# A change to a kernel

A Trainium2 kernel in Tile for eight cores. Each change is traced through the code before it is run; then its result is given, and at the end why.

## The inputs

From the reference program:

~~~python
kernel_name = 'mk_adj_ffn_d1_adj_r2_529861'
~~~

The reference program's inputs, by name, type and shape, before any split over the cores:

~~~text
x: bfloat16 [4096, 128]
adj: bfloat16 [4096, 4096]
L0_gnn_h0: bfloat16 [4096, 128]
L0_gnn_a: bfloat16 [256, 1]
L0_gnn_temp: bfloat16 [5]
L0_ffn_W_in: bfloat16 [128, 644]
L0_ffn_conv_w: bfloat16 [384, 4]
L0_ffn_conv_b: bfloat16 [384]
L0_ffn_dt_bias: bfloat16 [4]
L0_ffn_A_log: bfloat16 [4]
L0_ffn_D: bfloat16 [4]
L0_ffn_norm_w: bfloat16 [256]
L0_ffn_W_out: bfloat16 [256, 128]
L0_ffn_W_lin: bfloat16 [128, 128]
L0_ffn_b_lin: bfloat16 [128]
~~~

## The kernel

This version passes the check below.

~~~python
from concourse import mybir
import concourse.bass as bass
from concourse.replica_groups import get_cc_xor_peer_info
BF = mybir.dt.bfloat16
F32 = mybir.dt.float32
I32 = mybir.dt.int32
AF = mybir.ActivationFunctionType
OP = mybir.AluOpType
AX = mybir.AxisListType
GROUPS = [list(range(8))]
ALL = ("core_a", "core_b", "hbm")
KN = 8
TAIL = 4
SAFE = 8.0
FMAX = 33.0
W = 130
def input_shard_spec():
    return {
        "x": (ALL, None),
        "adj": (ALL, None),
        "L0_gnn_h0": (ALL, None),
    }
def bc(ap, axis, n):
    ap = ap.unsqueeze(axis)
    shape = list(ap.shape)
    shape[axis] = n
    return ap.broadcast_to(shape)
def kernel(tc, ins, outs):
    nc = tc.nc
    V, S, G, T = nc.vector, nc.scalar, nc.gpsimd, nc.tensor
    x_d, adj_d, h0_d = ins["x"][:, :], ins["adj"][:, :], ins["L0_gnn_h0"][:, :]
    a_d, temp_d = ins["L0_gnn_a"][:, :], ins["L0_gnn_temp"][:]
    out_d = outs[0][:, :]
    with tc.sbuf_pool(name="c", bufs=1) as cp, tc.sbuf_pool(name="w", bufs=2) as wp, \
            tc.psum_pool(name="ps", bufs=1) as pp, tc.manual_schedule():
        tiles = {}
        def sb(shape, dt, name):
            if name not in tiles:
                tiles[name] = cp.tile(shape, dt, name=name)
            return tiles[name]
        def ps(shape, dt, tag):
            return pp.tile(shape, dt, name=tag, tag=tag, bufs=2 if tag in ("sm", "tp") else 1)
        pid = V.partition_id()
        x_own = sb([128, 4, 128], BF, "x_own")
        nc.sync.dma_start(out=x_own[:], in_=x_d.rearrange("(t p) f -> p t f", p=128))
        a_sb = sb([128, 2], BF, "a_sb")
        nc.sync.dma_start(out=a_sb[:], in_=a_d.rearrange("(c p) o -> p (c o)", p=128))
        adjN = sb([128, 4, KN * 128], BF, "adjN")
        for hf in range(2):
            cols = slice(hf * KN * 64, (hf + 1) * KN * 64)
            nc.sync.dma_start(out=adjN[:, :, cols], in_=adj_d[:, cols].rearrange("(t p) c -> p t c", p=128))
        rows = sb([1, 16], BF, "rows")
        def row(lo, hi):
            return rows[0:1, lo:hi]
        nc.sync.dma_start(out=row(4, 9), in_=temp_d.unsqueeze(0))
        eps = sb([128, 1], F32, "eps")
        V.memset(eps[:], 1e-5)
        dummy = sb([128, 8], F32, "dummy")
        S.activation(dummy[:, 0:1], eps[:], AF.Abs_reciprocal_sqrt)
        ident = sb([128, 128], BF, "ident")
        V.memset(ident[:], 0.0)
        G.affine_select(out=ident[:], in_=ident[:], compare_op=OP.not_equal, fill=1.0, base=0,
                        pattern=[[-1, 128]], channel_multiplier=1)
        ones_bf = sb([128, 128], BF, "ones_bf")
        V.memset(ones_bf[:], 1.0)
        msg = sb([128, 4, W], BF, "msg")
        V.memset(msg[:, :, 128:130], 1.0)
        UX = sb([128, 32, 5, W], BF, "UX")
        V.memset(UX[:, :, 1:5, 128:130], 0.0)
        ones_f = sb([128, 128], F32, "ones_f")
        V.memset(ones_f[:], 1.0)
        ones_r = sb([1, 512], BF, "ones_r")
        V.memset(ones_r[:], 1.0)
        halos = sb([128, 9, 4], BF, "halos")
        V.memset(halos[:, 0, :], 0.0)
        zeros16 = sb([128, 16], F32, "zeros16")
        V.memset(zeros16[:], 0.0)
        asum = ps([128, 2], F32, "sm")
        ac = sb([128, 2], BF, "ac")
        tpx = ps([128, 4, 128], BF, "tp")
        xT = sb([128, 512], BF, "xT")
        f12 = ps([128, 4, 2], F32, "sm")
        st = sb([128, 4, 6], F32, "ln1_st")
        mv = sb([128, 4, 2], F32, "ln1_mv")
        rstd = sb([128, 4], F32, "ln1_rstd")
        f12s = sb([128, 2, 4], F32, "f12s")
        f2all = sb([128, 32], F32, "f2all")
        for t in range(4):
            T.transpose(tpx[:, t, :], x_own[:, t, :], ident[:])
        T.matmul(asum[:], ones_bf[:], a_sb[:], start=True, stop=True)
        S.copy(xT[:], tpx[:].rearrange("p t f -> p (t f)"))
        V.bn_stats(st[:, 0, :], x_own[:, 0, :])
        V.bn_stats(st[:, 1, :], x_own[:, 1, :])
        V.bn_stats(st[:, 2, :], x_own[:, 2, :])
        V.scalar_tensor_tensor(ac[:], asum[:], -1.0 / 128, a_sb[:], OP.mult, OP.add)
        V.bn_stats(st[:, 3, :], x_own[:, 3, :])
        for t in range(4):
            V.bn_aggr(mv[:, t, :], st[:, t, :])
        for t in range(4):
            T.matmul(f12[:, t, :], xT[:, t * 128:(t + 1) * 128], ac[:], start=True, stop=True)
        S.activation(rstd[:], mv[:, :, 1], AF.Abs_reciprocal_sqrt, bias=eps[:, 0:1])
        S.activation(dummy[:, 1:2], rstd[:, 0:1], AF.Exp)
        V.tensor_tensor(f12s[:, 1, :], f12[:, :, 1], rstd[:], OP.mult)
        V.tensor_tensor(f12s[:, 0, :], f12[:, :, 0], rstd[:], OP.mult)
        dst = UX[:, :, 0, :].rearrange("p (r t) f -> p r t f", r=8)
        with tc.collective(replica_groups=GROUPS, shared_outs=[f2all[:], dst], sems=2) as cc:
            recv, recv2 = cc.sems
            inc1 = cc.remote_dma_broadcast_einops(f2all[:].rearrange("p (r t) -> p r t", r=8), f12s[:, 1, :],
                                                  remote_sem=recv, repeat="R p t -> S p R t")
            nfc = sb([128, 4], F32, "nfc")
            fhl = sb([128, 2, 4], BF, "fhl")
            for t in range(4):
                V.tensor_scalar(msg[:, t, 0:128], x_own[:, t, :], mv[:, t, 0:1], rstd[:, t:t + 1], OP.subtract, OP.mult)
            V.tensor_scalar(nfc[:], f12s[:, 0, :], -FMAX, FMAX, OP.max, OP.min)
            V.tensor_scalar(nfc[:], nfc[:], -1.0, None, OP.mult)
            V.tensor_copy(fhl[:, 0, :], nfc[:])
            V.tensor_tensor(fhl[:, 1, :], nfc[:], fhl[:, 0, :], OP.subtract)
            inc2 = cc.remote_dma_broadcast_einops(dst, msg[:], remote_sem=recv2, repeat="R p t f -> S p R t f")
            cc.wait_inc(recv, inc1, acquire=[f2all[:]])
            cc.wait_inc(recv2, inc2, acquire=[dst])
        mT = sb([128, 32, 512], BF, "mT")
        lo = KN
        for n in (2, 2, 4, 4, 4, 4, 4):
            nc.sync.dma_start_transpose(out=mT[:, lo:lo + n, :], in_=adj_d[:, lo * 128:(lo + n) * 128])
            lo += n
        assert lo == 32
        h0 = sb([128, 4, 128], BF, "h0")
        w_in = sb([128, 644], BF, "w_in")
        w_out = sb([128, 2, 128], BF, "w_out")
        w_lin = sb([128, 128], BF, "w_lin")
        nc.sync.dma_start(out=h0[:], in_=h0_d.rearrange("(t p) f -> p t f", p=128))
        nc.sync.dma_start(out=w_in[:], in_=ins["L0_ffn_W_in"][:, :])
        wcb = sb([128, 384, 4], BF, "wcb")
        nc.sync.dma_start(out=wcb[:], in_=ins["L0_ffn_conv_w"][:, :].unsqueeze(0).broadcast_to([128, 384, 4]))
        alog = sb([128, 4], BF, "alog")
        nc.sync.dma_start(out=alog[:], in_=ins["L0_ffn_A_log"][:].unsqueeze(0).broadcast_to([128, 4]))
        cbn = sb([128, 5], BF, "cbn")
        nc.sync.dma_start(out=cbn[:, 0:3], in_=ins["L0_ffn_conv_b"][:].rearrange("(a p) -> p a", p=128))
        nc.sync.dma_start(out=cbn[:, 3:5], in_=ins["L0_ffn_norm_w"][:].rearrange("(a p) -> p a", p=128))
        nc.sync.dma_start(out=row(0, 4), in_=ins["L0_ffn_dt_bias"][:].unsqueeze(0))
        D4 = sb([128, 4], BF, "D4")
        nc.sync.dma_start(out=D4[:], in_=ins["L0_ffn_D"][:].unsqueeze(0).broadcast_to([128, 4]))
        bl = sb([128, 128], BF, "bl")
        nc.sync.dma_start(out=bl[:], in_=ins["L0_ffn_b_lin"][:].unsqueeze(0).broadcast_to([128, 128]))
        nc.sync.dma_start(out=w_out[:], in_=ins["L0_ffn_W_out"][:, :].rearrange("(a p) m -> p a m", p=128))
        nc.sync.dma_start(out=w_lin[:], in_=ins["L0_ffn_W_lin"][:, :])
        def transposed(p, tag):
            tp = ps([128, 2, 512], BF, tag)
            for j in range(2):
                for it in range(4):
                    T.transpose(tp[:, j, it * 128:(it + 1) * 128], adjN[:, it, (2 * p + j) * 128:(2 * p + j + 1) * 128], ident[:])
            return tp
        tps = {1: transposed(1, "tp"), 0: transposed(0, "tp")}
        nps1 = ps([128, 512], F32, "sm")
        for t in range(4):
            for k in range(2):
                T.matmul(nps1[:, t * 128:(t + 1) * 128], fhl[:, k, t:t + 1].broadcast_to([128, 128]), ident[:],
                         start=(k == 0), stop=(k == 1))
        E = sb([128, 32], F32, "E")
        D = sb([128, 32], F32, "D")
        f2c = sb([128, 32], F32, "f2c")
        nf2 = sb([128, 32], F32, "nf2")
        R_bc = sb([128, 512], BF, "R_bc")
        nf1 = sb([128, 512], F32, "nf1")
        V.tensor_scalar(f2c[:], f2all[:], -FMAX, FMAX, OP.max, OP.min)
        V.tensor_scalar(nf2[:], f2c[:], -1.0, None, OP.mult)
        S.activation(E[:], f2c[:], AF.Exp, scale=0.8)
        S.activation(D[:], f2c[:], AF.Exp, scale=0.2)
        S.activation(R_bc[:], nps1[:], AF.Exp, scale=0.8)
        S.copy(mT[:, 2:4, :], tps[1][:])
        S.copy(nf1[:], nps1[:])
        tps[3] = transposed(3, "tp")
        tps[2] = transposed(2, "sm")
        S.copy(mT[:, 6:8, :], tps[3][:])
        asq = sb([128, 2], F32, "asq")
        asq1 = sb([128, 1], F32, "asq1")
        flag = sb([128, 1], I32, "flag")
        V.scalar_tensor_tensor(asq[:], a_sb[:], 1.0, a_sb[:], OP.mult, OP.mult, accum_out=asq1[:])
        cps = ps([128, 6], F32, "sm")
        T.matmul(cps[:, 0:5], ones_r[:, 0:128], row(4, 9), start=True, stop=True)
        T.matmul(cps[:, 5:6], ones_f[:], asq1[:], start=True, stop=True)
        tri_le = sb([128, 128], F32, "tri_le")
        G.affine_select(out=tri_le[:], in_=ones_f[:], compare_op=OP.is_ge, fill=0.0, base=0,
                        pattern=[[1, 128]], channel_multiplier=-1)
        tri_gt = sb([128, 128], F32, "tri_gt")
        G.affine_select(out=tri_gt[:], in_=ones_f[:], compare_op=OP.is_gt, fill=0.0, base=0,
                        pattern=[[-1, 128]], channel_multiplier=1)
        tab = sb([128, 8, 8], F32, "tab")
        G.affine_select(out=tab[:], in_=ones_f[:, 0:64].rearrange("p (r q) -> p r q", r=8), compare_op=OP.is_gt,
                        fill=0.0, base=0, pattern=[[1, 8], [-1, 8]], channel_multiplier=0)
        trib_le = sb([128, 128], BF, "trib_le")
        G.tensor_copy(trib_le[:], tri_le[:])
        trib_gt = sb([128, 128], BF, "trib_gt")
        G.tensor_copy(trib_gt[:], tri_gt[:])
        Hbd = sb([128, 3, 2, 128], BF, "Hbd")
        Pbd = sb([128, 2, 128], BF, "Pbd")
        G.memset(Hbd[:].rearrange("p a b c -> p (a b c)").bitcast(F32), 0.0)
        G.memset(Pbd[:].rearrange("p a b -> p (a b)").bitcast(F32), 0.0)
        accs = [None] * 4
        order = []
        def product(it, j):
            if accs[it] is None:
                accs[it] = ps([128, 2, 130], F32, f"acc{it}")
            T.matmul(accs[it][:], UX[:, j, 1 + it, 0:128], UX[:, j, 0:it + 2:it + 1, 0:130],
                     start=(j == order[0]), stop=(j == order[-1]))
        coe = sb([128, 5], F32, "coe")
        c0, c1, c2, c3 = [coe[:, i:i + 1] for i in range(4)]
        k_s = sb([128, 4], F32, "k_s")
        msk = sb([128, 8], F32, "msk")
        def gnn_scalars():
            S.activation(coe[:], cps[:, 0:5], AF.Tanh, scale=0.5)
            V.tensor_scalar(flag[:], cps[:, 5:6], SAFE, None, OP.is_le)
            V.tensor_scalar(coe[:], coe[:], 0.5, 0.5, OP.mult, OP.add)
            V.tensor_scalar(k_s[:, 0:1], c2, -1.0, 1.0, OP.mult, OP.add)
            V.tensor_scalar(k_s[:, 1:2], c1, -1.0, 1.0, OP.mult, OP.add)
            V.tensor_tensor(k_s[:, 2:3], k_s[:, 1:2], c0, OP.mult)
            V.tensor_tensor(k_s[:, 3:4], k_s[:, 1:2], k_s[:, 2:3], OP.subtract)
            V.tensor_copy(msk[:], tab[:, bass.ds(pid, 1), :].rearrange("p o f -> p (o f)"))
        def quad(t):
            return t.rearrange("p j (t f) -> p j t f", t=4)
        for p, kind in ((1, "G"), (0, "P"), (3, "A"), (2, "P"), (4, "V"), (5, "V"), (6, "A"), (7, "V"), (8, "A"), (9, "V"),
                        (10, "V"), (11, "A"), (12, "V"), (13, "A"), (14, "V"), (15, "V")):
            tmp = wp.tile([128, 2, 512], BF, name="utmp2" if kind in "AG" else "utmp")
            for j in range(2):
                jj = slice(2 * p + j, 2 * p + j + 1)
                if kind == "A":
                    rt = wp.tile([128, 512], F32, name="rt", tag="t32")
                    S.activation(rt[:], nf1[:], AF.Relu, bias=nf2[:, jj])
                    S.activation(tmp[:, j, :], rt[:], AF.Exp, scale=0.8, bias=f2c[:, jj])
                else:
                    V.tensor_scalar(tmp[:, j, :], R_bc[:], E[:, jj], D[:, jj], OP.max, OP.mult)
            (G if kind in "AG" else V).tensor_tensor(
                UX[:, 2 * p:2 * p + 2, 1:5, 0:128], quad(tmp[:]),
                quad(tps[p][:] if kind == "P" else mT[:, 2 * p:2 * p + 2, :]), OP.mult)
            if p == 9:
                gnn_scalars()
        pairs = (0, 1, 2, 4, 3, 5, 7, 6, 9, 8, 10, 12, 11, 14, 15, 13)
        order = [2 * p + j for p in pairs for j in range(2)]
        for j in order[:-TAIL]:
            for it in range(4):
                product(it, j)
        x1_dram = tc.dram_tile([512, 128], F32, name="x1d")
        base0 = sb([128, 4, 128], F32, "base0")
        def gnn_features():
            zr = sb([128, 4], F32, "zr")
            g2 = sb([128, 4], F32, "g2")
            nz = sb([128, 4], F32, "nz")
            sv = sb([128, 4], F32, "sv")
            wv = sb([128, 4], F32, "wv")
            alpha = sb([128, 4], F32, "alpha")
            gj = sb([128, 4, 128], BF, "gj")
            fz = sb([128, 4, 128], F32, "fz")
            feat = sb([128, 4, 128], F32, "feat")
            clip = sb([128, 4, 128], F32, "clip")
            base = sb([128, 4, 128], F32, "base")
            featb = sb([128, 4, 128], BF, "featb")
            feats = [sb([128, 8, 128], BF, f"feats{it}") for it in range(4)]
            def steps(it):
                i1 = slice(it, it + 1)
                return (
                    lambda: V.reciprocal(zr[:, i1], accs[it][:, 0, 128:129]),
                    lambda: (V.scalar_tensor_tensor(gj[:, it, :], accs[it][:, 1, 0:128], 1.0, ident[:], OP.mult, OP.mult,
                                                    accum_out=g2[:, i1]),
                             S.activation(fz[:, it, :], accs[it][:, 0, 0:128], AF.Copy, scale=zr[:, i1])),
                    lambda: V.scalar_tensor_tensor(nz[:, i1], zr[:, i1], -0.5, zr[:, i1], OP.mult, OP.mult),
                    lambda: V.tensor_scalar(sv[:, i1], g2[:, i1], nz[:, i1], k_s[:, 0:1], OP.mult, OP.add),
                    lambda: V.scalar_tensor_tensor(feat[:, it, :], msg[:, it, 0:128], sv[:, i1], fz[:, it, :], OP.mult, OP.add),
                    lambda: V.tensor_scalar(clip[:, it, :], feat[:, it, :], -1e-6, 1e-6, OP.max, OP.min),
                    lambda: V.tensor_tensor(featb[:, it, :], feat[:, it, :], clip[:, it, :], OP.subtract))
            ops = sorted((k + 3 * it, it, k, f) for it in range(4) for k, f in enumerate(steps(it)))
            with tc.collective(replica_groups=GROUPS, shared_outs=[f[:] for f in feats], sems=4) as cc:
                incs = {}
                for _, it, k, f in ops:
                    f()
                    if k == 6:
                        incs[it] = cc.remote_dma_broadcast_einops(feats[it][:], featb[:, it, :], remote_sem=cc.sems[it],
                                                                  repeat="R p f -> S p R f")
                for it in range(4):
                    cc.wait_inc(cc.sems[it], incs[it], acquire=[feats[it][:]])
            V.scalar_tensor_tensor(base0[:], h0[:], k_s[:, 3:4], x_own[:], OP.mult, OP.add)
            V.tensor_scalar(wv[:], sv[:], k_s[:, 0:1], -1.0, OP.subtract, OP.mult)
            V.tensor_scalar(wv[:], wv[:], c1, k_s[:, 2:3], OP.mult, OP.add)
            V.tensor_scalar(alpha[:], wv[:], c3, c1, OP.mult, OP.subtract)
            V.scalar_tensor_tensor(alpha[:], alpha[:], -1.0, zr[:], OP.mult, OP.mult)
            for it in range(4):
                V.scalar_tensor_tensor(base[:, it, :], featb[:, it, :], wv[:, it:it + 1], base0[:, it, :], OP.mult, OP.add)
            return base, alpha, feats
        def keep_busy(src, n):
            wu = ps([128, 512], F32, "sm")
            for k in range(n):
                T.matmul(wu[:], src, R_bc[:], start=True, stop=True)
        wk = sb([128, 4, 384], BF, "wk")
        cbc = sb([128, 5], F32, "cbc")
        Dc = sb([128, 2], F32, "Dc")
        A_bc = sb([128, 16], F32, "A_bc")
        wos = sb([128, 2, 128], BF, "wos")
        W2 = sb([128, 2, 128], BF, "W2")
        def weights():
            S.activation(A_bc[:].rearrange("p (c h) -> p c h", c=4), bc(alog[:], 1, 4), AF.Exp)
            S.activation(dummy[:, 2:3], eps[:], AF.Abs_reciprocal_sqrt)
            S.copy(cbc[:], cbn[:])
            for k in range(4):
                G.tensor_tensor(wk[:, k, :], wcb[:, :, k], w_in[:, 256:640], OP.mult)
            for par in range(2):
                sl = slice(64 * par, 64 * par + 64)
                G.tensor_copy(Dc[sl, :], D4[sl, par::2])
            for _ in range(6):
                yield
            wtp = ps([128, 2, 128], BF, "sm")
            for a in range(2):
                T.transpose(wtp[:, a, :], w_out[:, a, :], ident[:])
            S.copy(wos[:], wtp[:])
            for _ in range(3):
                yield
            w2p = ps([128, 2, 128], F32, "tp")
            for a in range(2):
                T.matmul(w2p[:, a, :], wos[:, a, :], w_lin[:], start=True, stop=True)
            for a in range(2):
                S.activation(W2[:, a, :], w2p[:, a, :], AF.Copy, scale=cbc[:, 3 + a:4 + a])
        def gnn_output_and_ffn(base, alpha, feats, between=iter(())):
            x1 = sb([128, 4, 128], F32, "x1")
            xn2 = sb([128, 4, 128], BF, "xn2")
            xe = sb([128, 516], BF, "xe")
            st2 = sb([128, 4, 6], F32, "ln2_st")
            mv2 = sb([128, 4, 2], F32, "ln2_mv")
            rs2 = sb([128, 4], F32, "ln2_rstd")
            q = [ps([128, 128], F32, tag) for tag in ("acc0", "acc1", "acc2", "acc3")]
            for part in ((0,), (1,), (2, 3)):
                for it in range(4):
                    for t in part:
                        next(between, None)
                        for r in range(8):
                            T.matmul(q[it][:], UX[:, 4 * r + t, 1 + it, 0:128], feats[t][:, r, :],
                                     start=(t + r == 0), stop=(t + r == 10))
            tp2 = ps([128, 3, 128], BF, "tp")
            tp3 = ps([128, 128], BF, "tp")
            def x1_of(it):
                V.scalar_tensor_tensor(x1[:, it, :], q[it][:], alpha[:, it:it + 1], base[:, it, :], OP.mult, OP.add)
            def ln2_a(it, part=(0, 1, 2)):
                if 0 in part:
                    x1_of(it)
                if 1 in part:
                    V.bn_stats(st2[:, it, :], x1[:, it, :])
                if 2 in part:
                    V.bn_aggr(mv2[:, it, :], st2[:, it, :])
                    S.activation(rs2[:, it:it + 1], mv2[:, it, 1:2], AF.Abs_reciprocal_sqrt, bias=eps[:, 0:1])
            def ln2_b(it):
                V.tensor_scalar(xn2[:, it, :], x1[:, it, :], mv2[:, it, 0:1], rs2[:, it:it + 1], OP.subtract, OP.mult)
            ln2_a(0)
            ln2_a(1)
            ln2_b(0)
            x1_of(2)
            ln2_b(1)
            ln2_a(2, (1, 2))
            x1_of(3)
            ln2_a(3, (1, 2))
            ln2_b(2)
            S.activation(dummy[:, 5:6], eps[:], AF.Softplus)
            keep_busy(xn2[:, 0, :], 3)
            for it in range(3):
                T.transpose(tp2[:, it, :], xn2[:, it, :], ident[:])
            keep_busy(xn2[:, 0, :], 2)
            ln2_b(3)
            V.tensor_copy(xe[:, 4:388], tp2[:].rearrange("p t f -> p (t f)"))
            T.transpose(tp3[:], xn2[:, 3, :], ident[:])
            V.tensor_copy(xe[:, 388:516], tp3[:])
            dtp = ps([128, 4, 4], F32, "sm")
            T.matmul(dtp[:], ones_r[:, 0:128], bc(row(0, 4), 1, 4), start=True, stop=False)
            for c in range(3):
                T.matmul(dtp[:, c, :], xe[:, 4 + c * 128:132 + c * 128], w_in[:, 640:644], start=False, stop=False)
            with tc.collective(replica_groups=GROUPS, shared_outs=[halos[:]], sems=1) as cc:
                (recv,) = cc.sems
                inc = cc.remote_dma_broadcast_einops(halos[:, 1:9, :], xe[:, 512:516], remote_sem=recv, repeat="R p f -> S p R f")
                x1b = sb([128, 4, 128], F32, "x1b")
                G.tensor_tensor(x1b[:], x1[:], bc(bl[:], 1, 4), OP.add)
                cc.wait_inc(recv, inc, acquire=[halos[:]])
            x1p = sb([128, 2, 2, 128], F32, "x1p")
            nc.sync.dma_start(out=x1_dram[:, :].rearrange("(t p) f -> p t f", p=128), in_=x1b[:])
            nc.sync.dma_start(out=x1p[:], in_=x1_dram[:, :].rearrange("(h p u) f -> p h u f", h=2, u=2))
            T.matmul(dtp[:, 3, :], xe[:, 388:516], w_in[:, 640:644], start=False, stop=True)
            dt = sb([128, 16], F32, "dt")
            S.activation(dt[:], dtp[:].rearrange("p c h -> p (c h)"), AF.Softplus)
            S.activation(dummy[:, 3:4], dt[:, 0:1], AF.Silu)
            dA = sb([128, 16], F32, "dA")
            V.scalar_tensor_tensor(dA[:], dt[:], -1.0, A_bc[:], OP.mult, OP.mult)
            dAs = sb([128, 2, 16], BF, "dAs")
            V.tensor_copy(dAs[:, 0, :], dA[:])
            V.tensor_tensor(dAs[:, 1, :], dA[:], dAs[:, 0, :], OP.subtract)
            xs = sb([128, 5, 512], BF, "xs")
            hps = {}
            def conv(i, tag):
                hps[i] = ps([128, 512], F32, tag)
                lo = 4 if i == 2 else 0
                for k in range(4):
                    T.matmul(hps[i][:, lo:512], wk[:, k, i * 128:(i + 1) * 128], xe[:, lo + 1 + k:513 + k], start=(k == 0), stop=(k == 3))
            def zproj(i, tag):
                hps[i] = ps([128, 512], F32, tag)
                T.matmul(hps[i][:], w_in[:, (i - 3) * 128:(i - 2) * 128], xe[:, 4:516], start=True, stop=True)
            def silu(i):
                lo = 4 if i == 2 else 0
                if i < 3:
                    S.activation(xs[:, i, lo:512], hps[i][:, lo:512], AF.Silu, bias=cbc[:, i:i + 1])
                else:
                    S.activation(xs[:, i, :], hps[i][:], AF.Silu)
            conv(2, "acc0")
            cum = ps([128, 48], F32, "sm")
            for i, m in enumerate((trib_gt, trib_le, ones_bf)):
                for k in range(2):
                    T.matmul(cum[:, 16 * i:16 * i + 16], m[:], dAs[:, k, :], start=(k == 0), stop=(k == 1))
            V.tensor_copy(xe[:, 0:4], halos[:, bass.ds(pid, 1), :].rearrange("p o f -> p (o f)"))
            tdA = sb([128, 4, 4, 128], BF, "tdA")
            dAh = dAs[:, 0, :].rearrange("p (c h) -> p h c", c=4)
            def tdA_of(eng, h):
                eng.tensor_tensor(tdA[:, h], bc(trib_le[:], 1, 4), bc(dAh[:, h, :], 2, 128), OP.mult)
            for h in (0, 1, 3):
                tdA_of(G, h)
            tdA_of(V, 2)
            conv(0, "acc1")
            hp0 = ps([128, 4], F32, "sm")
            for k in range(4):
                T.matmul(hp0[:], wk[:, k, 256:384], xe[:, 1 + k:5 + k], start=(k == 0), stop=(k == 3))
            conv(1, "acc2")
            la = sb([128, 4], F32, "la")
            lmsg = sb([128, 2], F32, "lmsg")
            Lall = sb([128, 8, 2], F32, "Lall")
            V.tensor_reduce(la[:], cum[:, 32:48].rearrange("p (c h) -> p h c", c=4), AX.X, OP.add)
            for par in range(2):
                V.tensor_copy(lmsg[64 * par:64 * par + 64, :], la[64 * par:64 * par + 64, par::2])
            with tc.collective(replica_groups=GROUPS, shared_outs=[Lall[:]], sems=1) as cc:
                (recv,) = cc.sems
                inc = cc.remote_dma_broadcast_einops(Lall[:], lmsg[:], remote_sem=recv, repeat="R p f -> S p R f")
                cc.wait_inc(recv, inc, acquire=[Lall[:]])
            ecum = sb([128, 48], F32, "ecum")
            th = sb([128, 48], F32, "th")
            S.activation(th[:], cum[:], AF.Tanh, scale=0.5)
            V.tensor_scalar(ecum[:], th[:], -1.0, 1.0, OP.mult, OP.add)
            V.reciprocal(ecum[:], ecum[:])
            V.scalar_tensor_tensor(ecum[:], th[:], 1.0, ecum[:], OP.add, OP.mult)
            silu(2)
            S.activation(xs[:, 2, 0:4], hp0[:], AF.Silu, bias=cbc[:, 2:3])
            silu(0)
            silu(1)
            dk = sb([128, 28], F32, "dk")
            pf = sb([128, 16], F32, "pf")
            pc = sb([128, 8], F32, "pc")
            sfx = sb([128, 8], F32, "sfx")
            smsg = sb([128, 128], BF, "smsg")
            dec = ecum[:, 32:48]
            V.tensor_tensor(sfx[:, 4:8], dec[:, 8:12], dec[:, 12:16], OP.mult)
            V.tensor_copy(dk[:, 12:16], ecum[:, 12:16])
            V.tensor_tensor(sfx[:, 0:4], sfx[:, 4:8], dec[:, 4:8], OP.mult)
            V.tensor_tensor(dk[:, 8:12], ecum[:, 8:12], dec[:, 12:16], OP.mult)
            V.tensor_tensor(dk[:, 0:8], ecum[:, 0:8], sfx[:, 0:8], OP.mult)
            V.tensor_copy(pf[:, 4:8], dec[:, 0:4])
            V.tensor_tensor(dk[:, 0:16], dk[:, 0:16], dt[:], OP.mult)
            lam = sb([128, 2, 8], F32, "lam")
            suf = sb([128, 2, 8], F32, "suf")
            wq = sb([128, 2, 8], F32, "wq")
            wqb = sb([128, 8, 2], BF, "wqb")
            xw4 = sb([128, 4, 4, 64], BF, "xw4")
            xdt = sb([128, 4, 4, 64], BF, "xdt")
            xt = sb([128, 4, 192], BF, "xt")
            xps = {}
            def transposes(i, tag="tp"):
                xps[i] = ps([128, 4, 128], BF, tag)
                for c in range(4):
                    T.transpose(xps[i][:, c, :], xs[:, i, c * 128:(c + 1) * 128], ident[:])
            def scaled(out, i, w):
                V.tensor_tensor(out[:, :, 2 * i:2 * i + 2, :], xps[i][:].rearrange("p c (b f) -> p c b f", b=2),
                                bc(w.rearrange("p (c h) -> p c h", c=4)[:, :, 2 * i:2 * i + 2], 3, 64), OP.mult)
            Lm = mT[:, 8:12, :].rearrange("p h (c l) -> p h c l", c=4)
            Lmf = mT[:, 8:12, :]
            dfps = {}
            def segments(h, tag):
                dfp = ps([128, 512], F32, tag)
                T.matmul(dfp[:], trib_gt[:], tdA[:, h, :, :].rearrange("p c l -> p (c l)"), start=True, stop=True)
                dfps[h] = dfp
            transposes(2)
            transposes(0)
            zproj(3, "acc3")
            transposes(1, "sm")
            zproj(4, "acc0")
            V.tensor_tensor(dk[:, 16:24], ecum[:, 0:8], dec[:, 4:12], OP.mult)
            S.copy(xt[:, :, 0:128], xps[2][:])
            scaled(xw4, 0, dk[:, 0:16])
            V.tensor_copy(xt[:, :, 128:192], xt[:, :, 64:128])
            scaled(xw4, 1, dk[:, 0:16])
            xD = sb([128, 2, 512], BF, "xD")
            for pr in range(2):
                G.tensor_scalar(xD[:, pr, :], xs[:, pr, :], Dc[:, pr:pr + 1], None, OP.mult)
            silu(3)
            silu(4)
            ctp = ps([128, 4, 128], BF, "acc1")
            for c in range(4):
                T.transpose(ctp[:, c, :], xt[:, c, 64:192], ident[:])
            CT = sb([128, 512], BF, "CT")
            S.copy(CT[:], ctp[:].rearrange("p c l -> p (c l)"))
            Hp = ps([128, 2, 64], F32, "acc2")
            for par in range(2):
                for c in range(4):
                    T.matmul(Hp[64 * par:64 * par + 64, :, :], xt[:, c, 0:64], xw4[:, c, par::2, :], start=(c == 0), stop=(c == 3))
            scaled(xdt, 0, dt[:])
            V.tensor_copy(smsg[:].rearrange("p (f a) -> p a f", a=2), Hp[:])
            Sall = sb([128, 8, 128], BF, "Sall")
            with tc.collective(replica_groups=GROUPS, shared_outs=[Sall[:]], sems=1) as cc:
                (recv,) = cc.sems
                inc = cc.remote_dma_broadcast_einops(Sall[:].bitcast(F32), smsg[:].bitcast(F32), remote_sem=recv,
                                                     repeat="R p f -> S p R f")
                cc.wait_inc(recv, inc, acquire=[Sall[:]])
            scaled(xdt, 1, dt[:])
            V.tensor_tensor(pf[:, 8:12], dec[:, 0:4], dec[:, 4:8], OP.mult)
            V.tensor_tensor(dk[:, 24:28], dk[:, 16:20], dec[:, 8:12], OP.mult)
            V.tensor_tensor(pf[:, 12:16], pf[:, 8:12], dec[:, 8:12], OP.mult)
            V.scalar_tensor_tensor(lam[:], Lall[:].rearrange("p q a -> p a q"), -200.0, bc(msk[:], 1, 2), OP.max, OP.mult)
            V.tensor_tensor_scan(suf[:].rearrange("p a q -> p (a q)"), lam[:].rearrange("p a q -> p (a q)"),
                                 zeros16[:], 0.0, OP.add, OP.add)
            V.tensor_tensor(lam[:], bc(suf[:, :, 7], 2, 8), suf[:], OP.subtract)
            for par in range(2):
                sl = slice(64 * par, 64 * par + 64)
                V.tensor_copy(pc[sl, 2:8], pf[sl, 4 + par::2])
            segments(0, "acc3")
            segments(1, "acc0")
            segments(2, "sm")
            segments(3, "tp")
            Gm = sb([128, 4, 128], BF, "Gm")
            gp = ps([128, 4, 128], F32, "acc2")
            for c in range(4):
                T.matmul(gp[:, c, :], xs[0:64, 2, c * 128:(c + 1) * 128], CT[0:64, c * 128:(c + 1) * 128], start=True, stop=True)
            for h in range(2):
                S.activation(Lmf[:, h, :], dfps[h][:], AF.Exp)
            S.activation(wq[:], lam[:], AF.Exp)
            CdT = sb([128, 2, 2, 512], BF, "CdT")
            drow = sb([128, 2, 512], BF, "drow")
            for pr in range(2):
                rp = ps([128, 512], F32, ("acc1", "acc3")[pr])
                for par in range(2):
                    T.matmul(rp[64 * par:64 * par + 64, :], ones_bf[:, 0:64],
                             tdA[:, 2 * pr + par, :, :].rearrange("p c l -> p (c l)"), start=True, stop=True)
                S.activation(drow[:, pr, :], rp[:], AF.Exp)
            for h in (2, 3):
                S.activation(Lmf[:, h, :], dfps[h][:], AF.Exp)
            Y = [ps([128, 2, 256], F32, tag) for tag in ("acc1", "acc3")]
            xwl = sb([128, 6, 4, 64], BF, "xwl")
            for (o, lo, hi, dd) in ((0, 0, 3, ecum[:, 0:12]), (3, 0, 2, dk[:, 16:24]), (5, 0, 1, dk[:, 24:28])):
                G.tensor_tensor(xwl[:, o:o + hi - lo], xdt[:, lo:hi], bc(dd.rearrange("p (c h) -> p c h", h=4), 3, 64), OP.mult)
            M = mT[:, 12:16, :].rearrange("p h (c l) -> p h c l", c=4)
            Sw = sb([128, 8, 64, 2], BF, "Sw")
            V.tensor_tensor(Gm[:], gp[:], bc(trib_le[:], 1, 4), OP.mult)
            V.tensor_tensor(wqb[:], wq[:].rearrange("p a q -> p q a"), bc(msk[:], 2, 2), OP.mult)
            V.tensor_tensor(M[:, 0], Lm[:, 0], Gm[:], OP.mult)
            for qs in (slice(0, 4), slice(4, 8)):
                V.tensor_tensor(Sw[:, qs], Sall[:, qs].rearrange("p q (f a) -> p q f a", a=2), bc(wqb[:, qs], 2, 64), OP.mult)
            V.tensor_tensor(M[:, 1], Lm[:, 1], Gm[:], OP.mult)
            V.tensor_tensor(CdT[:, 1], bc(CT[:], 1, 2), drow[:], OP.mult)
            for c in range(1, 4):
                cols = slice(c * 128, (c + 1) * 128)
                for pr in range(2):
                    (V if c == 1 else G).tensor_scalar(CdT[:, 0, pr, cols], CdT[:, 1, pr, cols], pc[:, 2 * c + pr:2 * c + pr + 1],
                                                       None, OP.mult)
            for h in range(2, 4):
                V.tensor_tensor(M[:, h], Lm[:, h], Gm[:], OP.mult)
            Pp = ps([128, 64, 2], F32, "tp")
            for qq in range(8):
                T.matmul(Pp[:], ident[:], Sw[:, qq], start=(qq == 0), stop=(qq == 7))
            for hf in range(2):
                T.matmul(Y[hf][:], ident[:], xD[:, :, 256 * hf:256 * hf + 256], start=True, stop=False)
            for par in range(2):
                sl = slice(64 * par, 64 * par + 64)
                S.copy(Pbd[sl, :, sl], Pp[sl, :, :].rearrange("p f a -> p a f"))
            Hl = ps([128, 3, 2, 64], F32, "acc2")
            for t in range(1, 4):
                for par in range(2):
                    for c in range(t):
                        lag = t - 1 - c
                        T.matmul(Hl[64 * par:64 * par + 64, t - 1, :, :], xt[:, c, 0:64],
                                 xwl[:, (0, 3, 5)[lag] + c, par::2, :], start=(c == 0), stop=(c == t - 1))
            for par in range(2):
                S.copy(Hbd[64 * par:64 * par + 64, :, :, 64 * par:64 * par + 64], Hl[64 * par:64 * par + 64, :, :, :])
            S.activation(dummy[:, 4:5], eps[:], AF.Abs_reciprocal_sqrt)
            for pr in range(2):
                for c in range(4):
                    for par in range(2):
                        h = 2 * pr + par
                        T.matmul(Y[c // 2][64 * par:64 * par + 64, pr, c % 2 * 128:c % 2 * 128 + 128], xdt[:, c, h, :], M[:, h, c, :],
                                 start=False, stop=False)
            yg = sb([128, 2, 2, 256], BF, "yg")
            ysq = sb([128, 2, 2, 256], BF, "ysq")
            r2 = sb([128, 2, 2], F32, "r2")
            res = sb([128, 2, 2, 128], BF, "res")
            outv = out_d.rearrange("(r h p u) f -> p r h u f", p=128, h=2, u=2)
            fins = [mT[:, 16 + 4 * hf:20 + 4 * hf, :].rearrange("p a (b f) -> p (a b) f", b=2) for hf in range(2)]
            def last_products(hf):
                for pr in range(2):
                    for c in range(max(1, 2 * hf), 2 * hf + 2):
                        T.matmul(Y[hf][:, pr, c % 2 * 128:c % 2 * 128 + 128], Hbd[:, c - 1, pr, :],
                                 CdT[:, 1, pr, c * 128:(c + 1) * 128], start=False, stop=False)
                for pr in range(2):
                    if hf == 0:
                        T.matmul(Y[0][:, pr, 0:128], Pbd[:, pr, :], CdT[:, 1, pr, 0:128], start=False, stop=False)
                        T.matmul(Y[0][:, pr, 128:256], Pbd[:, pr, :], CdT[:, 0, pr, 128:256], start=False, stop=(pr == 1))
                    else:
                        T.matmul(Y[1][:, pr, :], Pbd[:, pr, :], CdT[:, 0, pr, 256:512], start=False, stop=(pr == 1))
            ops, sqs = [], []
            def gate(hf):
                cols = slice(256 * hf, 256 * hf + 256)
                V.tensor_tensor(yg[:, hf], Y[hf][:], xs[:, 3:5, cols], OP.mult)
                S.activation(ysq[:, hf, 0], yg[:, hf, 0], AF.Square)
                if hf:
                    S.activation(ysq[:, hf, 1], yg[:, hf, 1], AF.Square)
                else:
                    V.tensor_tensor(ysq[:, hf, 1], yg[:, hf, 1], yg[:, hf, 1], OP.mult)
            def project(hf):
                op = ps([128, 2, 128], F32, ("acc2", "tp")[hf])
                sq = ps([128, 2], F32, ("acc0", "sm")[hf])
                ops.append(op)
                sqs.append(sq)
                for u in range(2):
                    for pr in range(2):
                        T.matmul(op[:, u, :], yg[:, hf, pr, u::2], W2[:, pr, :], start=(pr == 0), stop=(pr == 1))
                for u in range(2):
                    for pr in range(2):
                        T.matmul(sq[:, u:u + 1], ysq[:, hf, pr, u::2], ones_bf[:, 0:1], start=(pr == 0), stop=(pr == 1))
                S.activation(r2[:, hf], sq[:], AF.Abs_reciprocal_sqrt, scale=1.0 / 256, bias=eps[:, 0:1])
            def result(hf):
                for u in range(2):
                    V.scalar_tensor_tensor(res[:, hf, u, :], ops[hf][:, u, :], r2[:, hf, u:u + 1], x1p[:, hf, u, :], OP.mult, OP.add)
            last_products(0)
            gate(0)
            last_products(1)
            project(0)
            gate(1)
            project(1)
            with tc.collective(replica_groups=GROUPS, shared_outs=fins, sems=2) as cc:
                result(0)
                result(1)
                for arm in tc.SwitchCoreId([mybir.EngineType.Pool], n=128):
                    rank = arm.logical % 8
                    for hf in range(2):
                        if rank:
                            peer = get_cc_xor_peer_info(arm.logical, rank)
                            cc.remote_dma(fins[hf][:, rank, :], res[:, hf].rearrange("p u f -> p (u f)"),
                                          remote_sem=cc.sems[hf], pid=peer.peer_pid, routing_id=peer.peer_routing_id,
                                          dma_engine_mask=peer.peer_dma_mask)
                        else:
                            if hf == 0:
                                cc.wait_entry_barrier(synchronizes=fins)
                            total = sum(get_cc_xor_peer_info(arm.logical ^ r, r).peer_dma_mask.bit_count() for r in range(1, 8))
                            cc.wait_inc(cc.sems[hf], total, acquire=[fins[hf]])
            nc.scalar.dma_start(out=outv[:, 0], in_=res[:])
            for hf in range(2):
                nc.sync.dma_start(out=outv[:, 1:8, hf], in_=fins[hf][:, 1:8, :].rearrange("p r (u f) -> p r u f", u=2))
        def exact_softmax():
            def along_partitions(col, name):
                dg = wp.tile([128, 4, 128], F32, name="dg", tag="t32")
                for k in range(4):
                    V.tensor_scalar(dg[:, k, :], ident[:], col[:, k:k + 1], None, OP.mult)
                bps = ps([128, 512], F32, "sm")
                T.matmul(bps[:], ones_f[:], dg[:].rearrange("p t f -> p (t f)"), start=True, stop=True)
                if name is None:
                    return bps
                out = sb([128, 512], F32, name)
                V.tensor_copy(out[:], bps[:])
                return out
            gmx = sb([128, 4, 8], F32, "gmx")
            for c8 in range(8):
                fps = along_partitions(f2all[:, 4 * c8:4 * c8 + 4], None)
                for it in range(4):
                    ar = wp.tile([128, 1024], BF, name="ar", tag="utmp")
                    nc.sync.dma_start(out=ar[:, 0:512], in_=adj_d[it * 128:(it + 1) * 128, c8 * 512:(c8 + 1) * 512])
                    tp = ps([128, 4, 128], BF, "tp")
                    for k in range(4):
                        T.transpose(tp[:, k, :], ar[:, k * 128:(k + 1) * 128], ident[:])
                    V.tensor_scalar(mT[:, 4 * c8:4 * c8 + 4, it * 128:(it + 1) * 128], tp[:], 0.0, None, OP.is_gt)
                    pen = wp.tile([128, 512], F32, name="pen", tag="t32")
                    V.tensor_scalar(pen[:], ar[:, 0:512], 0.0, -1e38, OP.is_le, OP.mult)
                    V.tensor_tensor(pen[:], pen[:], fps[:], OP.add)
                    V.tensor_reduce(gmx[:, it, c8:c8 + 1], pen[:], AX.X, OP.max)
            g4 = sb([128, 4], F32, "g4")
            V.tensor_reduce(g4[:], gmx[:], AX.X, OP.max)
            V.tensor_tensor(g4[:], g4[:], f12s[:, 0, :], OP.add)
            V.scalar_tensor_tensor(g4[:], g4[:], 0.2, g4[:], OP.mult, OP.max)
            f1_bc = along_partitions(f12s[:, 0, :], "nf1")
            m_bc = along_partitions(g4, "m_bc")
            for j in range(32):
                sj = wp.tile([128, 512], F32, name="sj", tag="t32")
                uj = wp.tile([128, 1024], BF, name="uj", tag="utmp")
                V.tensor_scalar(sj[:], f1_bc[:], f2all[:, j:j + 1], None, OP.add)
                V.scalar_tensor_tensor(sj[:], sj[:], 0.2, sj[:], OP.mult, OP.max)
                V.tensor_tensor(sj[:], sj[:], m_bc[:], OP.subtract)
                V.tensor_scalar(sj[:], sj[:], 0.0, None, OP.min)
                S.activation(uj[:, 0:512], sj[:], AF.Exp)
                V.tensor_tensor(UX[:, j, 1:5, 0:128], uj[:, 0:512].rearrange("p (t f) -> p t f", t=4),
                                mT[:, j, :].rearrange("p (t f) -> p t f", t=4), OP.mult)
                for it in range(4):
                    product(it, j)
        for it in range(4):
            for j in order[-TAIL:]:
                product(it, j)
        feat_parts = gnn_features()
        keep_busy(ident[:], 7)
        gnn_output_and_ffn(*feat_parts, weights())
        safe = nc.values_load(flag[0:1, 0:1], min_val=0, max_val=1)
        with tc.If(safe == 0):
            accs = [None] * 4
            order = list(range(32))
            exact_softmax()
            gnn_output_and_ffn(*gnn_features())
~~~

## The check

Each version is built for the chip and then run in the instruction-level simulator with its race detector on. The run must end, and the outputs must be finite and agree with the reference within bounds. A version can fail by a data race, a semaphore race, a deadlock, NaN or inf, wrong values, a read of memory that it has not written, or a refusal by the build. The simulator fills memory that was never written with NaN and refuses most reads of bytes that still belong to an earlier tile. Tile gives a tile its slot at its first write; tiles of one tag take their slots in the order in which the code first writes them, while other ready work may be reordered; a deadlock over slots is found when the kernel is built. The race detector takes semaphore waits and drains, with what follows from them, as order. Queue order serves between TensorE's matmuls and transposes, except in the row-tile case below; on another engine it does not order a compute instruction's write after an earlier compute instruction's read, whatever the distance. It also counts as data races, when nothing orders them, two engines on one PSUM bank and 32-partition quadrant, reads included; two matmuls from different row tiles of one tiling mode into one bank and quadrant; and two Pool instructions in which different Q7 cores both read or both write the same 16 partitions, the cores being counted from each operand's start partition. A wait on an engine's compute instruction covers its earlier compute instructions. Most reads of SBUF or PSUM bytes last written under another tensor's name are refused, padding included.

## Change 1, to the kernel above

~~~diff
--- before.py
+++ after.py
@@ -293,6 +293,7 @@
         cbc = sb([128, 5], F32, "cbc")
         Dc = sb([128, 2], F32, "Dc")
         A_bc = sb([128, 16], F32, "A_bc")
+        Dd = sb([128, 2, 128], BF, "Dd")
         wos = sb([128, 2, 128], BF, "wos")
         W2 = sb([128, 2, 128], BF, "W2")
         def weights():
@@ -304,6 +305,8 @@
             for par in range(2):
                 sl = slice(64 * par, 64 * par + 64)
                 G.tensor_copy(Dc[sl, :], D4[sl, par::2])
+            for pr in range(2):
+                G.tensor_scalar(Dd[:, pr, :], ident[:], Dc[:, pr:pr + 1], None, OP.mult)
             for _ in range(6):
                 yield
             wtp = ps([128, 2, 128], BF, "sm")
@@ -412,9 +415,8 @@
             dAh = dAs[:, 0, :].rearrange("p (c h) -> p h c", c=4)
             def tdA_of(eng, h):
                 eng.tensor_tensor(tdA[:, h], bc(trib_le[:], 1, 4), bc(dAh[:, h, :], 2, 128), OP.mult)
-            for h in (0, 1, 3):
+            for h in range(4):
                 tdA_of(G, h)
-            tdA_of(V, 2)
             conv(0, "acc1")
             hp0 = ps([128, 4], F32, "sm")
             for k in range(4):
@@ -480,14 +482,17 @@
             zproj(3, "acc3")
             transposes(1, "sm")
             zproj(4, "acc0")
+            G.tensor_tensor(pf[:, 8:12], dec[:, 0:4], dec[:, 4:8], OP.mult)
+            G.tensor_tensor(dk[:, 24:28], dk[:, 16:20], dec[:, 8:12], OP.mult)
+            G.tensor_tensor(pf[:, 12:16], pf[:, 8:12], dec[:, 8:12], OP.mult)
+            for par in range(2):
+                sl = slice(64 * par, 64 * par + 64)
+                G.tensor_copy(pc[sl, 2:8], pf[sl, 4 + par::2])
             V.tensor_tensor(dk[:, 16:24], ecum[:, 0:8], dec[:, 4:12], OP.mult)
             S.copy(xt[:, :, 0:128], xps[2][:])
             scaled(xw4, 0, dk[:, 0:16])
             V.tensor_copy(xt[:, :, 128:192], xt[:, :, 64:128])
             scaled(xw4, 1, dk[:, 0:16])
-            xD = sb([128, 2, 512], BF, "xD")
-            for pr in range(2):
-                G.tensor_scalar(xD[:, pr, :], xs[:, pr, :], Dc[:, pr:pr + 1], None, OP.mult)
             silu(3)
             silu(4)
             ctp = ps([128, 4, 128], BF, "acc1")
@@ -499,8 +504,12 @@
             for par in range(2):
                 for c in range(4):
                     T.matmul(Hp[64 * par:64 * par + 64, :, :], xt[:, c, 0:64], xw4[:, c, par::2, :], start=(c == 0), stop=(c == 3))
+            V.scalar_tensor_tensor(lam[:], Lall[:].rearrange("p q a -> p a q"), -200.0, bc(msk[:], 1, 2), OP.max, OP.mult)
             scaled(xdt, 0, dt[:])
+            V.tensor_tensor_scan(suf[:].rearrange("p a q -> p (a q)"), lam[:].rearrange("p a q -> p (a q)"),
+                                 zeros16[:], 0.0, OP.add, OP.add)
             V.tensor_copy(smsg[:].rearrange("p (f a) -> p a f", a=2), Hp[:])
+            V.tensor_tensor(lam[:], bc(suf[:, :, 7], 2, 8), suf[:], OP.subtract)
             Sall = sb([128, 8, 128], BF, "Sall")
             with tc.collective(replica_groups=GROUPS, shared_outs=[Sall[:]], sems=1) as cc:
                 (recv,) = cc.sems
@@ -508,16 +517,6 @@
                                                      repeat="R p f -> S p R f")
                 cc.wait_inc(recv, inc, acquire=[Sall[:]])
             scaled(xdt, 1, dt[:])
-            V.tensor_tensor(pf[:, 8:12], dec[:, 0:4], dec[:, 4:8], OP.mult)
-            V.tensor_tensor(dk[:, 24:28], dk[:, 16:20], dec[:, 8:12], OP.mult)
-            V.tensor_tensor(pf[:, 12:16], pf[:, 8:12], dec[:, 8:12], OP.mult)
-            V.scalar_tensor_tensor(lam[:], Lall[:].rearrange("p q a -> p a q"), -200.0, bc(msk[:], 1, 2), OP.max, OP.mult)
-            V.tensor_tensor_scan(suf[:].rearrange("p a q -> p (a q)"), lam[:].rearrange("p a q -> p (a q)"),
-                                 zeros16[:], 0.0, OP.add, OP.add)
-            V.tensor_tensor(lam[:], bc(suf[:, :, 7], 2, 8), suf[:], OP.subtract)
-            for par in range(2):
-                sl = slice(64 * par, 64 * par + 64)
-                V.tensor_copy(pc[sl, 2:8], pf[sl, 4 + par::2])
             segments(0, "acc3")
             segments(1, "acc0")
             segments(2, "sm")
@@ -541,8 +540,11 @@
                 S.activation(Lmf[:, h, :], dfps[h][:], AF.Exp)
             Y = [ps([128, 2, 256], F32, tag) for tag in ("acc1", "acc3")]
             xwl = sb([128, 6, 4, 64], BF, "xwl")
-            for (o, lo, hi, dd) in ((0, 0, 3, ecum[:, 0:12]), (3, 0, 2, dk[:, 16:24]), (5, 0, 1, dk[:, 24:28])):
-                G.tensor_tensor(xwl[:, o:o + hi - lo], xdt[:, lo:hi], bc(dd.rearrange("p (c h) -> p c h", h=4), 3, 64), OP.mult)
+            for pr in range(2):
+                hs = slice(2 * pr, 2 * pr + 2)
+                for (o, lo, hi, dd) in ((0, 0, 3, ecum[:, 0:12]), (3, 0, 2, dk[:, 16:24]), (5, 0, 1, dk[:, 24:28])):
+                    G.tensor_tensor(xwl[:, o:o + hi - lo, hs], xdt[:, lo:hi, hs],
+                                    bc(dd.rearrange("p (c h) -> p c h", h=4)[:, :, hs], 3, 64), OP.mult)
             M = mT[:, 12:16, :].rearrange("p h (c l) -> p h c l", c=4)
             Sw = sb([128, 8, 64, 2], BF, "Sw")
             V.tensor_tensor(Gm[:], gp[:], bc(trib_le[:], 1, 4), OP.mult)
@@ -559,11 +561,12 @@
                                                        None, OP.mult)
             for h in range(2, 4):
                 V.tensor_tensor(M[:, h], Lm[:, h], Gm[:], OP.mult)
+            for hf in range(2):
+                for pr in range(2):
+                    T.matmul(Y[hf][:, pr, :], Dd[:, pr, :], xs[:, pr, 256 * hf:256 * hf + 256], start=(pr == 0), stop=False)
             Pp = ps([128, 64, 2], F32, "tp")
             for qq in range(8):
                 T.matmul(Pp[:], ident[:], Sw[:, qq], start=(qq == 0), stop=(qq == 7))
-            for hf in range(2):
-                T.matmul(Y[hf][:], ident[:], xD[:, :, 256 * hf:256 * hf + 256], start=True, stop=False)
             for par in range(2):
                 sl = slice(64 * par, 64 * par + 64)
                 S.copy(Pbd[sl, :, sl], Pp[sl, :, :].rearrange("p f a -> p a f"))
~~~

### Trace

1. The hunks, in order.
 a. New SBUF tile `Dd` [128, 2, 128] BF, 512 bytes per partition, pool `c`.
 b. In `weights()`, two `G.tensor_scalar` write `Dd[:, pr, :]` from `ident` and `Dc[:, pr:pr + 1]`.
 c. `tdA_of` runs on G for h = 0 to 3; the V call for h = 2 goes.
 d. After `zproj(4, "acc0")`, G writes `pf[:, 8:12]`, `dk[:, 24:28]`, `pf[:, 12:16]` and `pc[sl, 2:8]`; `xD` and its G writes go.
 e. The `lam`, `suf`, `lam` V chain moves up among `scaled(xdt, 0, ...)` and the `smsg` copy.
 f. The old V block for `pf`, `dk[:, 24:28]`, `lam`, `suf`, `pc` goes.
 g. `xwl` is written in six G pieces, by head pair.
 h. The `xD` identity matmuls into `Y` become `Dd` matmuls on `xs`, now before `Pp`.

2. Hunks a and b: who writes `Dc` before `Dd` reads it? `G.tensor_copy(Dc[sl, :], D4[sl, par::2])` fills partitions 0-63 and 64-127, both columns, since `par::2` of 4 gives 2. `ident` was written by V and by G's `affine_select`. `Dc` is [128, 2] F32, a legal per-partition scalar, and `ident` and `Dd` are in SBUF, so Pool may touch them. The Trainium skill's GPSIMD page says consecutive Pool instructions do not order different cores; the dependence on `Dc` is a tile dependence, for which a wait is generated. `weights()` is consumed by `next(between, None)`: 3 parts give 4 + 4 + 8 = 16 calls, and the generator yields 6 + 3 = 9 times, so call 10 finishes it. The `Dd` lines precede the first yield and run at call 1. In the second, conditional pass `between` is empty, and `Dd` stays from the first. No fault.

3. Hunk c: does G have its operands for h = 2? `trib_le` and `dAh` are SBUF tiles, and `tdA[:, 2]` is [128, 4, 128], the same form as the other heads. Readers come later: `segments(2, "sm")` and the `rp` matmuls for pr = 1, par = 0. They read by the same name, so the producer's engine changes only the semaphore. This closes.

4. Hunk d, first line: `G.tensor_tensor(pf[:, 8:12], dec[:, 0:4], dec[:, 4:8], OP.mult)`. `dec = ecum[:, 32:48]`, fully written by the V lines on `ecum[:]` above. SBUF only, sizes 4 and 4. The third line reads `pf[:, 8:12]`, just written by G on the same cores, and `dec[:, 8:12]`. Both have writers.

5. Hunk d, second line: `G.tensor_tensor(dk[:, 24:28], dk[:, 16:20], dec[:, 8:12], OP.mult)`. Who has written `dk[:, 16:20]` by then? The writes to `dk` printed above it are `dk[:, 12:16]`, `dk[:, 8:12]`, `dk[:, 0:8]` and `dk[:, 0:16]` with `dt`. Together they cover columns 0 to 15 and nothing beyond. The next is `V.tensor_tensor(dk[:, 16:24], ecum[:, 0:8], dec[:, 4:12], OP.mult)`, and in the new text it stands after the inserted G lines, with the G line for `dk[:, 24:28]` ahead of it.

6. Could the dependence tracker still place the V write first? The dependencies come from the order in which the code issues the accesses. The G read is recorded with no earlier writer of columns 16 to 19. The V write then becomes a write after that read and must wait for G, so any schedule that keeps the dependences has G read first. In the old text the V line on `dk[:, 16:24]` stood well before the old `dk[:, 24:28]` line, so the move inverted the pair.

7. Could an earlier pass have filled the columns? `dk` is made by `sb`, cached by name in pool `c` with bufs=1. The first call of `gnn_output_and_ffn` is unconditional and is the first to create `dk`; the second call sits in `tc.If(safe == 0)`, after it. No memset of `dk` exists. On the first call, 4 columns by 128 partitions of fp32 are read unwritten. The tile has its slot already, from the write of `dk[:, 12:16]`, so this is no slot question; the bytes themselves were never written.

8. Consequence if the read were let through: `dk[:, 24:28]` becomes NaN. It is the `dd` of the (5, 0, 1) piece of `xwl`, so `xwl[:, 5]` is NaN, and `Hl` for t = 3, c = 0 (lag 2, index 5 + 0) accumulates it. `Hbd[:, 2]` then enters `Y[1]` through `last_products(1)`. The bad value is used, not discarded, and would reach the output.

9. Rest of hunk d: `G.tensor_copy(pc[sl, 2:8], pf[sl, 4 + par::2])` takes columns 4 + par, 6 + par and onward to 15, which is 6 values into 6. `pf[:, 4:8]` comes from V earlier and 8 to 15 from G. For par = 1 the operand starts at partition 64, so by the check's counting other cores read there than in the full-width G lines. The copy depends on the `pf[:, 12:16]` write, and a wait on that covers the earlier G lines. The neighbour after it is the `xwl` work, which waits on `xdt` from V; what orders those two is a separate, weaker question.

10. Hunks e and f: `lam` reads `Lall`, acquired by its `wait_inc` earlier, and `msk`, from `gnn_scalars`. `suf` reads `lam` and `zeros16`; the second `lam` reads `suf`. The order is kept, all on V, and `wq` reads `lam` later. Closed.

11. Hunk g: for pr = 0, o = 0: `xwl[:, 0:3, 0:2]` from `xdt[:, 0:3, 0:2]` and `dd` [128, 3, 2] broadcast to 64. For pr = 1, o = 5: `xwl[:, 5:6, 2:4]`, with `dd` [128, 1, 2]. The shapes agree and the six pieces cover the whole tile.

12. Hunk h: `Y[hf]` is 2 x 256 fp32 = 2048 bytes, one bank. The pr = 0 matmul has start, which clears the bank's bits; pr = 1 without it lands on clear bits at columns 256 to 511 and overwrites, as the Trainium skill's PSUM page states for trn2. `Dd` is diagonal, so the product equals the old `xD`. Later groups use start=False. Sound.

13. Weighing: the space, the `Y` accumulation and the scan chain hold. The certain fault, on every schedule, is the read of `dk[:, 16:20]` before its only writer. It comes ahead of any possible Pool ordering issue around `pc`, and before a NaN could reach an output. The forecast is a refusal or failure on a read of never-written memory, with NaN as the neighbouring form.

Verdict before the run: it reads memory that it has not written, or goes out of bounds (chance of passing: 3 in 100).

### Result

The version read memory that it had not written, or went out of bounds.

~~~text
concourse.bass_interp.WorkerFailure: Worker process crashed during simulation: 1 (exit code 1), 2 (exit code 1), 3 (exit code 1), 4 (exit code 1), 5 (exit code 1)
Worker 1 raised RuntimeError: Attempt to read data for sbuf tensor dk_881 (id: 126) accessed memory that's uninitialized
(The other workers' errors are in this exception's `raised`, and on stderr.)
~~~

## Trying a fix

Steps 5 to 7 found this fault. The message's tensor `dk_881` is `dk`; the G line for `dk[:, 24:28]` reads `dk[:, 16:20]` before its only writer. The repair must issue the V write of `dk[:, 16:24]` first, leaving the arithmetic on G.

~~~diff
--- before.py
+++ after.py
@@ -483,4 +483,5 @@
             transposes(1, "sm")
             zproj(4, "acc0")
+            V.tensor_tensor(dk[:, 16:24], ecum[:, 0:8], dec[:, 4:12], OP.mult)
             G.tensor_tensor(pf[:, 8:12], dec[:, 0:4], dec[:, 4:8], OP.mult)
             G.tensor_tensor(dk[:, 24:28], dk[:, 16:20], dec[:, 8:12], OP.mult)
@@ -489,5 +490,4 @@
                 sl = slice(64 * par, 64 * par + 64)
                 G.tensor_copy(pc[sl, 2:8], pf[sl, 4 + par::2])
-            V.tensor_tensor(dk[:, 16:24], ecum[:, 0:8], dec[:, 4:12], OP.mult)
             S.copy(xt[:, :, 0:128], xps[2][:])
             scaled(xw4, 0, dk[:, 0:16])
~~~

The V write of `dk[:, 16:24]` now precedes the G read, so Tile makes G wait for it; its own inputs are complete by then. No tile, bank or count changes. The `pf` and `pc` reads have earlier writers. The remaining risk is the second `pc` copy, which starts at partition 64, next to full-width Pool work. The `Dc` copies have the same form in the passing kernel, so the risk weighs little. Chance of passing: 85 in 100.

The patched version passed the check.

The pass confirms that no second fault of the kinds checked stood behind the read on the paths that the run took; the patched version was not run on a chip. The patch cures the fault: G now waits for the V write, a wait that the data needs. Only G lines stood between the old and new places, so V's code order is unchanged and no part of the change is given up. Moving the `dk[:, 24:28]` line below the V line would serve too. The run tested all hunks together and proves none alone.

## Why change 1 failed

Tile takes dependences from program order, so a read waits only for writes issued before it. The rule of unwritten memory comes from the check's text, and the order from the code. Before the change, the V write stood ahead of the read.

A chip would be harmed too: `dk[:, 24:28]` would be computed from whatever SBUF held. Not run on a chip.

The trace in hindsight. The forecast was right. Steps 5 to 7 decided it, and they hold. Step 8's path to NaN was not run, since the simulator stopped at the read. Step 12 says too much where it calls the `Dd` product equal to the old `xD`: `xD` was a BF tile, so the product was rounded to bf16 before the identity matmul, while the `Dd` matmul adds the unrounded product to `Y` in fp32. The difference is rounding alone and had no part in the failure. Step 9 left open what orders the `pc` copies against the `xwl` work on Pool; the patched version has the same G lines and passed the check, which settles nothing about the chip.

To carry over. When a line is moved up, on its own engine or to another, list for each column range it reads the line that writes it, and check that this writer still stands earlier in the code; Tile orders a read only after writes already issued.
